# Tap sums of the outer window rows move from TensorE to VectorE: regrouped cells, own-row buffer, apply order and PE schedule

A Trainium2 kernel in raw Bass, reviewed for correctness before it was run.

## The reference

~~~python
import numpy as np
import jax
import jax.numpy as jnp
def _softmax(x, axis=-1):
    return jax.nn.softmax(x, axis=axis)
def _gelu(x):
    return jax.nn.gelu(x, approximate=True)
def _silu(x):
    return jax.nn.silu(x)
def _sigmoid(x):
    return jax.nn.sigmoid(x)
def _layernorm(x, axis=-1, eps=1e-05):
    m = jnp.mean(x, axis=axis, keepdims=True)
    v = jnp.var(x, axis=axis, keepdims=True)
    return (x - m) / jnp.sqrt(v + eps)
def _scatter_add(tgt, idx, src, axis=0):
    return tgt.at[idx].add(src)
def _segment_sum(src, seg, n):
    return jax.ops.segment_sum(src, seg, n)
kernel_name = 'mk_conv_preact_d2_conv_nchw256_r4_79ef8e'
def setup_inputs(seed: int=0):
    np.random.seed(seed)
    _w = jnp.asarray
    def _rec_inputs():
        import jax
        import jax.numpy as jnp
        _gk = jax.random.key(seed)
        x = 7.22e-05 + 1 * jax.random.normal(jax.random.fold_in(_gk, 1), (8, 64, 16, 16), jnp.float32)
        return x
    x = _rec_inputs()
    def _L0_conv_setup():
        import jax, jax.numpy as jnp
        import numpy as np
        N_, C_, H_, W_ = (8, 64, 16, 16)
        HEADS = 8
        KS = 3
        K2 = KS * KS
        OUT = 64
        HD = OUT // HEADS
        STRIDE = 1
        PAD = 1
        def _conv2d(x, w, b):
            out = jax.lax.conv_general_dilated(x, w, (STRIDE, STRIDE), [(PAD, PAD), (PAD, PAD)], dimension_numbers=('NCHW', 'OIHW', 'NCHW'))
            return out + b[None, :, None, None]
        key = jax.random.key(seed)
        ks = jax.random.split(key, 8)
        s = 0.05
        return {'input_features': jax.random.normal(ks[0], (N_, C_, H_, W_), jnp.float32), 'Wq': jax.random.normal(ks[1], (OUT, C_), jnp.float32) * s, 'Wk': jax.random.normal(ks[2], (OUT, C_), jnp.float32) * s, 'Wv': jax.random.normal(ks[3], (OUT, C_), jnp.float32) * s, 'off_w': jax.random.normal(ks[4], (HEADS * K2 * 2, C_, KS, KS), jnp.float32) * 0.01, 'off_b': jnp.zeros((HEADS * K2 * 2,), jnp.float32), 'attn_w': jax.random.normal(ks[5], (HEADS * K2, C_, KS, KS), jnp.float32) * 0.01, 'attn_b': jnp.zeros((HEADS * K2,), jnp.float32), 'Wo': jax.random.normal(ks[6], (OUT, OUT), jnp.float32) * s}
    _L0_conv_all = _L0_conv_setup()
    _L0_conv_in = {k: v for k, v in _L0_conv_all.items() if k in ('Wq', 'Wk', 'Wv', 'off_w', 'off_b', 'attn_w', 'attn_b', 'Wo')}
    del _L0_conv_all
    def _L1_conv_setup():
        import jax, jax.numpy as jnp
        import numpy as np
        from jax import lax
        EPS = 1e-05
        GROUPS = 32
        def conv2d(x, w, padding):
            return lax.conv_general_dilated(x, w, window_strides=(1, 1), padding=[(padding, padding), (padding, padding)], dimension_numbers=('NCHW', 'OIHW', 'NCHW'))
        def group_norm(x, gamma, beta):
            B, C, H, W = x.shape
            xg = x.reshape(B, GROUPS, C // GROUPS, H, W)
            mean = xg.mean(axis=(2, 3, 4), keepdims=True)
            var = xg.var(axis=(2, 3, 4), keepdims=True)
            xn = ((xg - mean) * lax.rsqrt(var + EPS)).reshape(B, C, H, W)
            return xn * gamma[None, :, None, None] + beta[None, :, None, None]
        def top_pool(x):
            return lax.cummax(x, axis=2, reverse=True)
        def left_pool(x):
            return lax.cummax(x, axis=3, reverse=True)
        key = jax.random.key(seed)
        ks = jax.random.split(key, 8)
        B, dim, H, W = (8, 64, 32, 32)
        cdim = 32
        s = lambda fan: 1.0 / np.sqrt(fan)
        return {'x': jax.random.normal(ks[0], (B, dim, H, W), jnp.float32), 'p1_w': jax.random.normal(ks[1], (cdim, dim, 3, 3), jnp.float32) * s(dim * 9), 'p1_b': jnp.zeros((cdim,), jnp.float32), 'p2_w': jax.random.normal(ks[2], (cdim, dim, 3, 3), jnp.float32) * s(dim * 9), 'p2_b': jnp.zeros((cdim,), jnp.float32), 'p_w': jax.random.normal(ks[3], (dim, cdim, 3, 3), jnp.float32) * s(cdim * 9), 'p_gn_g': jnp.ones((dim,), jnp.float32), 'p_gn_b': jnp.zeros((dim,), jnp.float32), 'c1_w': jax.random.normal(ks[4], (dim, dim, 1, 1), jnp.float32) * s(dim), 'gn1_g': jnp.ones((dim,), jnp.float32), 'gn1_b': jnp.zeros((dim,), jnp.float32), 'c2_w': jax.random.normal(ks[5], (dim, dim, 3, 3), jnp.float32) * s(dim * 9), 'c2_b': jnp.zeros((dim,), jnp.float32)}
    _L1_conv_all = _L1_conv_setup()
    _L1_conv_in = {k: v for k, v in _L1_conv_all.items() if k in ('p1_w', 'p1_b', 'p2_w', 'p2_b', 'p_w', 'p_gn_g', 'p_gn_b', 'c1_w', 'gn1_g', 'gn1_b', 'c2_w', 'c2_b')}
    del _L1_conv_all
    return {'x': x, 'L0_conv_Wq': _L0_conv_in['Wq'], 'L0_conv_Wk': _L0_conv_in['Wk'], 'L0_conv_Wv': _L0_conv_in['Wv'], 'L0_conv_off_w': _L0_conv_in['off_w'], 'L0_conv_off_b': _L0_conv_in['off_b'], 'L0_conv_attn_w': _L0_conv_in['attn_w'], 'L0_conv_attn_b': _L0_conv_in['attn_b'], 'L0_conv_Wo': _L0_conv_in['Wo'], 'L1_conv_p1_w': _L1_conv_in['p1_w'], 'L1_conv_p1_b': _L1_conv_in['p1_b'], 'L1_conv_p2_w': _L1_conv_in['p2_w'], 'L1_conv_p2_b': _L1_conv_in['p2_b'], 'L1_conv_p_w': _L1_conv_in['p_w'], 'L1_conv_p_gn_g': _L1_conv_in['p_gn_g'], 'L1_conv_p_gn_b': _L1_conv_in['p_gn_b'], 'L1_conv_c1_w': _L1_conv_in['c1_w'], 'L1_conv_gn1_g': _L1_conv_in['gn1_g'], 'L1_conv_gn1_b': _L1_conv_in['gn1_b'], 'L1_conv_c2_w': _L1_conv_in['c2_w'], 'L1_conv_c2_b': _L1_conv_in['c2_b']}
def reference(x, L0_conv_Wq, L0_conv_Wk, L0_conv_Wv, L0_conv_off_w, L0_conv_off_b, L0_conv_attn_w, L0_conv_attn_b, L0_conv_Wo, L1_conv_p1_w, L1_conv_p1_b, L1_conv_p2_w, L1_conv_p2_b, L1_conv_p_w, L1_conv_p_gn_g, L1_conv_p_gn_b, L1_conv_c1_w, L1_conv_gn1_g, L1_conv_gn1_b, L1_conv_c2_w, L1_conv_c2_b):
    import jax
    import jax.numpy as jnp
    def _L0_conv_ref(input_features, Wq, Wk, Wv, off_w, off_b, attn_w, attn_b, Wo):
        import jax, jax.numpy as jnp
        import numpy as np
        N_, C_, H_, W_ = (8, 64, 16, 16)
        HEADS = 8
        KS = 3
        K2 = KS * KS
        OUT = 64
        HD = OUT // HEADS
        STRIDE = 1
        PAD = 1
        def _conv2d(x, w, b):
            out = jax.lax.conv_general_dilated(x, w, (STRIDE, STRIDE), [(PAD, PAD), (PAD, PAD)], dimension_numbers=('NCHW', 'OIHW', 'NCHW'))
            return out + b[None, :, None, None]
        x = input_features
        N, C, H, W = x.shape
        q = jnp.einsum('oc,nchw->nohw', Wq, x)
        k = jnp.einsum('oc,nchw->nohw', Wk, x)
        v = jnp.einsum('oc,nchw->nohw', Wv, x)
        offsets = _conv2d(x, off_w, off_b)
        aw = jax.nn.sigmoid(_conv2d(x, attn_w, attn_b))
        Ho, Wo_sp = (offsets.shape[2], offsets.shape[3])
        gx_base = jnp.linspace(-1.0, 1.0, Wo_sp)
        gy_base = jnp.linspace(-1.0, 1.0, Ho)
        off = offsets.reshape(N, HEADS, K2, 2, Ho, Wo_sp)
        gx = gx_base[None, None, None, None, :] + off[:, :, :, 0] * (2.0 / W)
        gy = gy_base[None, None, None, :, None] + off[:, :, :, 1] * (2.0 / H)
        xp = (gx + 1.0) * 0.5 * (W - 1)
        yp = (gy + 1.0) * 0.5 * (H - 1)
        x0 = jnp.floor(xp).astype(jnp.int32)
        y0 = jnp.floor(yp).astype(jnp.int32)
        x1 = x0 + 1
        y1 = y0 + 1
        wx1 = xp - x0
        wx0 = 1.0 - wx1
        wy1 = yp - y0
        wy0 = 1.0 - wy1
        vf = v.reshape(N, HEADS, HD, H * W)
        def corner(yi, xi, wgt):
            valid = ((yi >= 0) & (yi < H) & (xi >= 0) & (xi < W)).astype(v.dtype)
            idx = (jnp.clip(yi, 0, H - 1) * W + jnp.clip(xi, 0, W - 1)).reshape(N, HEADS, -1)
            g = jnp.take_along_axis(vf, idx[:, :, None, :], axis=3)
            g = g.reshape(N, HEADS, HD, K2, Ho, Wo_sp)
            return g * (wgt * valid)[:, :, None]
        sampled = corner(y0, x0, wy0 * wx0) + corner(y0, x1, wy0 * wx1) + corner(y1, x0, wy1 * wx0) + corner(y1, x1, wy1 * wx1)
        awr = aw.reshape(N, HEADS, K2, Ho, Wo_sp)
        head_out = jnp.einsum('nhckxy,nhkxy->nhcxy', sampled, awr)
        combined = head_out.reshape(N, OUT, Ho, Wo_sp)
        return jnp.einsum('oc,nchw->nohw', Wo, combined)
    def _L1_conv_ref(x, p1_w, p1_b, p2_w, p2_b, p_w, p_gn_g, p_gn_b, c1_w, gn1_g, gn1_b, c2_w, c2_b):
        import jax, jax.numpy as jnp
        import numpy as np
        from jax import lax
        EPS = 1e-05
        GROUPS = 32
        def conv2d(x, w, padding):
            return lax.conv_general_dilated(x, w, window_strides=(1, 1), padding=[(padding, padding), (padding, padding)], dimension_numbers=('NCHW', 'OIHW', 'NCHW'))
        def group_norm(x, gamma, beta):
            B, C, H, W = x.shape
            xg = x.reshape(B, GROUPS, C // GROUPS, H, W)
            mean = xg.mean(axis=(2, 3, 4), keepdims=True)
            var = xg.var(axis=(2, 3, 4), keepdims=True)
            xn = ((xg - mean) * lax.rsqrt(var + EPS)).reshape(B, C, H, W)
            return xn * gamma[None, :, None, None] + beta[None, :, None, None]
        def top_pool(x):
            return lax.cummax(x, axis=2, reverse=True)
        def left_pool(x):
            return lax.cummax(x, axis=3, reverse=True)
        p1 = jax.nn.relu(conv2d(x, p1_w, 1) + p1_b[None, :, None, None])
        pool1 = top_pool(p1)
        p2 = jax.nn.relu(conv2d(x, p2_w, 1) + p2_b[None, :, None, None])
        pool2 = left_pool(p2)
        p_gn1 = group_norm(conv2d(pool1 + pool2, p_w, 1), p_gn_g, p_gn_b)
        gn1 = group_norm(conv2d(x, c1_w, 0), gn1_g, gn1_b)
        relu1 = jax.nn.relu(p_gn1 + gn1)
        out = jax.nn.relu(conv2d(relu1, c2_w, 1) + c2_b[None, :, None, None])
        return out
    def _gn(v, G=32, eps=1e-05):
        B_, C_, H_, W_ = v.shape
        g = v.reshape(B_, G, C_ // G, H_, W_)
        m = jnp.mean(g, axis=(2, 3, 4), keepdims=True)
        s = jnp.var(g, axis=(2, 3, 4), keepdims=True)
        return ((g - m) / jnp.sqrt(s + eps)).reshape(v.shape)
    def _ln_c(v, eps=1e-06):
        m = jnp.mean(v, axis=1, keepdims=True)
        s = jnp.var(v, axis=1, keepdims=True)
        return (v - m) / jnp.sqrt(s + eps)
    def _ln_t(v, eps=1e-05):
        m = jnp.mean(v, axis=-1, keepdims=True)
        s = jnp.var(v, axis=-1, keepdims=True)
        return (v - m) / jnp.sqrt(s + eps)
    def _to_tokens(v):
        B_, C_, H_, W_ = v.shape
        return v.reshape(B_, C_, H_ * W_).transpose(0, 2, 1)
    def _from_tokens(t, like):
        B_, C_, H_, W_ = like.shape
        return t.transpose(0, 2, 1).reshape(B_, C_, H_, W_)
    x = x + _L0_conv_ref(_gn(x), L0_conv_Wq, L0_conv_Wk, L0_conv_Wv, L0_conv_off_w, L0_conv_off_b, L0_conv_attn_w, L0_conv_attn_b, L0_conv_Wo)
    x = x + _L1_conv_ref(_gn(x), L1_conv_p1_w, L1_conv_p1_b, L1_conv_p2_w, L1_conv_p2_b, L1_conv_p_w, L1_conv_p_gn_g, L1_conv_p_gn_b, L1_conv_c1_w, L1_conv_gn1_g, L1_conv_gn1_b, L1_conv_c2_w, L1_conv_c2_b)
    return x
_drawn_inputs = setup_inputs
def setup_inputs(seed=0):
    import zlib
    import numpy as np
    out = dict(_drawn_inputs(seed))
    spreads = {'L0_conv_off_b': (0.0, 0.1),
     'L0_conv_attn_b': (0.0, 0.8),
     'L1_conv_p1_b': (0.0, 0.481),
     'L1_conv_p2_b': (0.0, 0.746),
     'L1_conv_p_gn_g': (1.0, 0.2),
     'L1_conv_p_gn_b': (0.0, 0.277),
     'L1_conv_gn1_g': (1.0, 0.2),
     'L1_conv_gn1_b': (0.0, 0.1),
     'L1_conv_c2_b': (0.0, 0.1)}
    factors = {'L0_conv_attn_w': 3.18}
    for name, (base, spread) in spreads.items():
        noise = np.random.default_rng([zlib.crc32(name.encode()), seed]).standard_normal(out[name].shape)
        drawn = base * np.exp(spread * noise) if base else spread * noise
        out[name] = jnp.asarray(drawn.astype(out[name].dtype))
    for name, factor in factors.items():
        out[name] = (out[name] * factor).astype(out[name].dtype)
    return out
~~~

## The kernel before

This version passed the check below.

Parts that the change does not touch are left out, as marked.

~~~python
from contextlib import ExitStack
import numpy as np
import concourse.bass as bass
from concourse import mybir
ALU = mybir.AluOpType
ACT = mybir.ActivationFunctionType
F32 = mybir.dt.float32
F32R = mybir.dt.float32r
I32 = mybir.dt.int32
AX_X = mybir.AxisListType.X
N, C, H, W = 8, 64, 16, 16
HEADS, KS = 8, 3
K2 = KS * KS
HD = C // HEADS
CD = 32
P = 128
HALF = N // 2
DUO = 2
HW = H * W
PW = W + 2
NCH = 3 * K2 * HEADS
KHW = K2 * HEADS * W
EPS = 1e-5
LO_ROW = 32
STEP = 0.5 * (W - 1) * (2.0 / W)
CHUNKS = ((0, 2), (2, 4), (6, 4), (10, 4), (14, 2))
NC = len(CHUNKS)
XM = 4
CKM = K2 * XM * HEADS
CXM = XM * HEADS
CVM = XM * C
CONV_BANKS = ((1,), (0, 1), (0, 1), (0, 1), (0,))
WIN = 2
ND = 2 * WIN + 1
PADX = W - 1
VW = W + 2 * PADX
FULL = 2 * (W - 1) + 1
DX = [1, 2, 2, 2, 1]
ROWS = (2, 1, 3, 0, 4)
CELL0 = {2: 0, 1: 5, 3: 10, 0: 15, 4: 18}
CELLS = 21
GROUPS = ((0, 8, 2), (8, 15, 3), (15, 18, 4))
OWN_ROW = 4
APPLY = (4, 2, 1, 3, 0)
RANGES = ((0, 5), (5, 9), (9, PW))
BEFORE = (0, 1, 2, 0, 0)
BETWEEN = (3, 2, 2, 0, 0)
WARM_LOAD, WARM_START, WARM_CHUNK = 14, 18, (0, 0, 0, 16, 10)
WARM_IN = (5, 4, 0)
PARTS = 3
G0, G_IN, G_C1, G_P, NORMS = 0, 1, 3, 5, 7
C_GT = 0
C_GB = C_GT + 2 * P
C_GD = C_GB + P
C_RAMP = C_GD + P
C_ID = C_RAMP + 2 * W - 1
NCONST = C_ID + P
def shape_constants():
    c = np.zeros((P, NCONST), np.float32)
    i = np.arange(P)
    c[i, C_ID + i] = 1
    same_group = (i[:, None] % C) // 2 == (i[None, :] % C) // 2
# ... lines 63 to 66 left out
    c[:, C_RAMP:C_RAMP + 2 * W - 1] = np.arange(1 - W, W)
    return c
def build(nc, x, consts, w_off, w_v, off_bias, w_o, w12, b12, wp, wc1, wc2, vecs, out):
    with ExitStack() as ctx:
        def sb(name, shape, dt=F32):
            return ctx.enter_context(nc.sbuf_tensor(name, shape, dt))
        def sem(name):
            return ctx.enter_context(nc.semaphore(name))
        cst = sb("cst", [P, NCONST])
        x_b = sb("x_b", [P, HALF, HW])
        x_t = sb("x_t", [C, N, HW])
        w12_s = sb("w12_s", [P, K2, C])
        wc1_s = sb("wc1_s", [P, C])
        wc2_s = sb("wc2_s", [P, K2, C])
        wp_s = sb("wp_s", [P, K2, 2, C])
        w_v_s = sb("w_v_s", [P, C])
        bias_s = sb("bias_s", [P, NCH])
        bias_r = sb("bias_r", [P, NCH], F32R)
        ones_r = sb("ones_r", [P, P], F32R)
        u = sb("u", [P, 3 * K2, W, HEADS])
        mod = sb("mod", [P, K2, W, HEADS])
        beyond = sb("beyond", [P, 2 * CKM])
        hat = sb("hat", [P, 2, ND, 2 * CKM])
        wy = sb("wy", [P, ND, CKM])
        prod = sb("prod", [P, CELLS * CKM])
        cell_t = sb("cell_t", [P, 5, P])
        cell = sb("cell", [P, 3, CXM])
        v = sb("v", [P, ND, W + 2 * WIN, C])
        part = sb("part", [P, PARTS, ND, CVM])
        comb_t = sb("comb_t", [P, W // 2, P])
        w_o_s = sb("w_o_s", [P, C])
        edge = sb("edge", [P, CKM])
        vmin = sb("vmin", [P, NC])
        vfar_sum = sb("vfar_sum", [P, NC])
        vflag = sb("vflag", [P, 2, NC])
        vtotal = sb("vtotal", [1, 1])
        vcount = sb("vcount", [1, 1], I32)
        ones = sb("ones", [P, 1])
        warm = sb("warm", [P, 1])
        pow_out = sb("pow_out", [P, 1])
        vfar = part[:, :, :, :].rearrange("p b d s -> p (b d s)")[:, 0:VW * C].rearrange("p (x c) -> p x c", c=C)
        fmove = sb("fmove", [P, 1])
        fcell = sb("fcell", [P, W * HEADS])
        hat_flat = hat[:, :, :, :].rearrange("p b d s -> p (b d s)")
        fdist = hat_flat[:, 0:2 * KHW].rearrange("p (a k q) -> p a k q", a=2, k=K2)
        fprod = hat_flat[:, 2 * KHW:3 * KHW].rearrange("p (k q) -> p k q", k=K2)
        fpart = hat_flat[:, 3 * KHW:3 * KHW + W * C].rearrange("p (x c) -> p x c", c=C)
        far_sum = prod[:, 0:W * C].rearrange("p (x c) -> p x c", c=C)
        far_t = prod[:, W * C:2 * W * C].rearrange("p (j q) -> p j q", q=P)
        vec_s = sb("vec_s", [P, 5])
        b12_s = sb("b12_s", [P, 1])
# ... lines 118 to 123 left out
        neg_b = sb("neg_b", [P, 1])
        w_raw = prod[:, 0:K2 * NCH].rearrange("p (t q) -> p t q", q=NCH)
        with ExitStack() as conv_scope:
            def conv_sb(name, shape, dt=F32R):
                return conv_scope.enter_context(nc.sbuf_tensor(name, shape, dt))
# ... lines 129 to 146 left out
        psum = ctx.enter_context(nc.psum_tensor("bank", [P, 8, 512], F32))
# ... lines 148 to 221 left out
        far_added = sem("far_added")
        v_dram = nc.dram_tensor("v_rows", [P + 2 * (H - 1) * N, W * C], F32, kind="Internal").ap()
        block = ctx.enter_context(nc.Block())
        x_d = x.rearrange("n c h w -> n c (h w)")
        out_d = out.rearrange("(a n) c h w -> n a c (h w)", a=2)
        lo, hi = slice(0, C), slice(C, P)
        def inner(tile, n0, n, part=slice(0, P)):
            return tile[part, n0:n0 + n, 1:H + 1, 1:W + 1]
        def rows_cols(ap):
            return ap.rearrange("p (y x) -> p y x", x=W)
        def pair_stats(s):
            b, q = {G_IN: (5, 0), G_IN + 1: (4, 0), G_C1: (2, HW), G_C1 + 1: (6, HW), G_P: (0, HW),
                    G_P + 1: (4, HW)}[s]
            return bank[b][:, q:q + 3 * DUO]
        def cell_blocks(c, g):
            q0, q1, _ = GROUPS[g]
            cols = (q1 - q0) * CHUNKS[c][1] * HEADS
            n = -(-cols // P)
            return n, cols // n, 2 * g, bank[(2, 3, 2)[g]]
        def cells_ps(c, i):
            cx = CHUNKS[c][1] * HEADS
            if CELL0[i] >= GROUPS[-1][0]:
                return bank[3][:, 2 * P:2 * P + 3 * cx]
            return cell_bank[:, CELL0[i] * cx:(CELL0[i] + 5) * cx]
        R12_BANK, C1_BANK, P_BANK, OUT_BANK = (0, 4), (2, 6), (0, 4), (2, 6)
        def pair_banks(b):
            return psum[:, b:b + 2, 0:HW]
        @block.sync
        def _(sp):
            sp.dma_start(x_b[lo, :, :], x_d[0:HALF].rearrange("n c p -> c n p")).then_inc(ld_x[0], 16)
            sp.dma_start(cst[:, 0:C_GB], consts[:, 0:C_GB]).then_inc(ld_gt, 16)
            sp.dma_start(w_raw[lo], w_off).then_inc(ld_w0[1], 16)
            sp.wait_ge(bias_zero, 1)
            for row in (0, LO_ROW):
                sp.dma_start(bias_s[row:row + 1, :], off_bias).then_inc(ld_w0[2], 16)
            for rows in (lo, hi):
                sp.dma_start(w_v_s[rows, :], w_v).then_inc(ld_w0[0], 16)
            sp.dma_start(w_o_s[:, :], w_o).then_inc(ld_w0[3], 16)
            sp.dma_start(cst[:, C_GB:], consts[:, C_GB:]).then_inc(ld_cst, 16)
            sp.dma_start(vec_s[:, :], vecs).then_inc(ld_vec, 16)
            sp.dma_start(b12_s[:, :], b12).then_inc(ld_vec, 16)
            sp.wait_ge(v_ready, 1)
            for i in (4, 1, 3, 0):
                d = (i - WIN) * N
                dst, src = (slice(0, P - d), slice(d, P)) if d > 0 else (slice(-d, P), slice(0, P + d))
                sp.dma_start(v[dst, i, WIN:WIN + W, :], v[src, WIN, WIN:WIN + W, :]).then_inc(v_moved[i], 16)
            for rows in (lo, hi):
# ... lines 269 to 277 left out
            sp.wait_ge(flag_sb, 1)
            count = sp.value_load(vcount[0:1, 0:1], min_val=0, max_val=2 * NC * P)
            with sp.If(count > 0):
                sp.wait_ge(far_row_done, 1)
# ... lines 282 to 298 left out
        def _(pool):
# ... lines 300 to 308 left out
            nc.gpsimd.tensor_tensor(pow_out[:, :], ones[:, :], half_pow[:, 0:1], ALU.pow).then_inc(pow_warm, 1)
            def rstd(s, cols):
                pool.wait_ge(var_ready, s + 1)
                nc.gpsimd.tensor_tensor(ab[:, s, 2, 0:cols], ab[:, s, 1, 0:cols], half_pow[:, 0:cols],
# ... lines 313 to 320 left out
            nc.gpsimd.memset(wp_s[:, :, :, :], 0.0).then_inc(wp_zero, 1)
            pool.wait_ge(off_ps, NC)
            nc.gpsimd.memset(keep[:, :], 1.0).then_inc(keep_ready, 1)
            pool.wait_ge(keep_ready, 1)
# ... lines 325 to 330 left out
        DVE_IMAGES = 6
# ... lines 332 to 336 left out
        def _(act):
# ... lines 338 to 368 left out
            def copy_offsets(c):
# ... lines 370 to 381 left out
                last.then_inc(u_ready, 1)
            def distances(c, d0, d1):
                x0, w = CHUNKS[c]
                ck = K2 * w * HEADS
                xs = slice(x0, x0 + w)
                act.wait_ge(u_ready, c + 1)
                if d0 == 0:
                    nc.scalar.activation(mod[:, :, xs, :], u[:, 2 * K2:, xs, :], ACT.Sigmoid).then_inc(mod_ready, 1)
                    if c >= 2:
                        act.wait_ge(hat_used, c - 1)
                for d in range(d0, d1):
                    nc.scalar.activation(
                        hat[:, c % 2, d, 0:2 * ck].rearrange("p (k x h) -> p k x h", x=w, h=HEADS),
                        u[:, 0:2 * K2, xs, :], ACT.Abs, bias=float(WIN - d), scale=STEP).then_inc(dist_done, 1)
            def hats(c):
                ck = K2 * CHUNKS[c][1] * HEADS
                act.wait_ge(dist_done, ND * (c + 1))
                nc.scalar.activation(beyond[:, 0:2 * ck], hat[:, c % 2, WIN, 0:2 * ck], ACT.Relu, bias=-float(WIN),
                                     accum_out=vfar_sum[:, c:c + 1]).then_inc(far_test, 1)
# ... lines 401 to 403 left out
            def copy_sums(c, g):
                n, size, b0, bank_ps = cell_blocks(c, g)
                act.wait_ge(tap_ps, len(GROUPS) * c + g + 1)
                if c:
                    act.wait_ge(cell_ps, len(GROUPS) * (c - 1) + g + 1)
                nc.scalar.activation(cell_t[0:size, b0:b0 + n, :],
                                     bank_ps[0:size, 0:n * P].rearrange("p (b q) -> p b q", q=P),
                                     ACT.Copy).then_inc(cell_ts, 1)
            def evacuate(c):
                x0, w = CHUNKS[c]
                act.wait_ge(part_used, ND * (c + 1))
                nc.scalar.activation(comb_t[:, x0 // 2:(x0 + w) // 2, :],
                                     comb_bank[:, 0:w * C].rearrange("p (j q) -> p j q", q=P),
                                     ACT.Copy).then_inc(comb_ts, 1)
            copy_high(2)
            copy_offsets(0)
            distances(0, 0, ND)
            hats(0)
            copy_values()
            copy_offsets(1)
            distances(1, 0, 1)
            for c in range(NC):
                if c:
                    evacuate(c - 1)
                    if c + 1 < NC:
                        distances(c + 1, 0, 1)
                for g in range(len(GROUPS)):
                    copy_sums(c, g)
                    if c + 1 < NC:
                        distances(c + 1, g + 1, g + 2)
                if c + 1 < NC:
                    distances(c + 1, ND - 1, ND)
                    hats(c + 1)
                if c + 2 < NC:
                    copy_offsets(c + 2)
            evacuate(NC - 1)
            def branches(g):
                act.wait_ge(r12_ps, g + 1)
                both = pair_banks(R12_BANK[g])
                if g:
                    act.wait_ge(scanned, 1)
                nc.scalar.activation(r12[:, 1], both[hi], ACT.Relu, bias=b12_s[hi, 0:1]).then_inc(r12_ready, 1)
                if g:
                    act.wait_ge(scanned, 2)
                nc.scalar.activation(r12[:, 0].rearrange("p r (x y) -> p r y x", y=H),
                                     both[lo].rearrange("p r (y x) -> p r y x", x=W), ACT.Relu,
                                     bias=b12_s[lo, 0:1]).then_inc(r12_ready, 1)
            def affine_c(g):
                act.wait_ge(norm_ready, g + 2)
                for r in range(2):
# ... lines 454 to 471 left out
            for n in range(1, HALF, 2):
                act.wait_ge(res_ready, n + 1)
                for half, rows in enumerate((lo, hi)):
                    act.dma_start(out_d[n, half], res[rows, n, :]).then_inc(stored, 16)
        @block.vector
        def _(ve):
            steps = [0]
            def tick(ins):
                steps[0] += 1
                ins.then_inc(step, 1)
                return steps[0]
            def link(ins):
                ve.wait_ge(step, tick(ins))
            def norm_stats(s, views):
                cols = len(views)
# ... lines 487 to 495 left out
                last.then_inc(stats_in, 1)
            def variance(s, cols, stat):
                ve.wait_ge(stats_ps, s + 1)
                link(nc.vector.tensor_copy(ab[:, s, 0:2, 0:cols], stat.rearrange("p (n t) -> p t n", t=2)))
                link(nc.vector.tensor_tensor(sq[:, s, 0:cols], ab[:, s, 0, 0:cols], ab[:, s, 0, 0:cols], ALU.mult))
                nc.vector.scalar_tensor_tensor(ab[:, s, 1, 0:cols], ab[:, s, 1, 0:cols], EPS, sq[:, s, 0:cols],
                                               ALU.add, ALU.subtract).then_inc(var_ready, 1)
            def pair_variance(s):
                ve.wait_ge(stats_ps, s + 1)
# ... lines 505 to 507 left out
                nc.vector.scalar_tensor_tensor(ab[:, s, 1, 0:DUO], means[:, 1], EPS, sq[:, s, 0:DUO],
                                               ALU.add, ALU.add).then_inc(var_ready, 1)
                link(nc.vector.tensor_copy(ab[:, s, 0, 0:DUO], means[:, 0]))
            def affine(s, cols, gamma=None, beta=None, extra=None):
                ve.wait_ge(rstd_ready, s + 1)
                scale, shift = ab[:, s, 2, 0:cols], ab[:, s, 3, 0:cols]
# ... lines 514 to 520 left out
            def far_displacements():
# ... lines 522 to 552 left out
                ROW, CELL = 5, 8
                per_row = ROW + FULL * CELL
                ve.wait_ge(part_used, ND * NC)
                first = run(0, [lambda: nc.vector.memset(vfar[:, :, :], 0.0),
                                lambda: nc.vector.memset(far_sum, 0.0)])
# ... lines 558 to 571 left out
                for par in range(2):
                    add_input(par, 0, CHUNKS[-1][0] // 2).then_inc(far_added, 1)
                ve.wait_ge(far_added, 2)
            def add_input(par, j0, j1):
# ... lines 576 to 588 left out
            norm_stats(G0, [x_b[:, n, :] for n in range(HALF)])
            variance(G0, N, bank[7][:, 0:2 * N])
            ve.wait_ge(ld_w0[1], 32)
            ve.wait_ge(zeroed, 2)
# ... lines 593 to 597 left out
            for n in range(DVE_IMAGES):
                to, image, scale, shift = image_parts(n)
                nc.vector.tensor_scalar(to, image, scale, shift, ALU.mult, ALU.add).then_inc(g_ready, 1)
            ve.wait_ge(g_ready, N)
            for r, (xa, xb) in enumerate(RANGES):
                nc.vector.tensor_copy(g_pair[lo, xa:xb], g_t[:, xa:xb]).then_inc(g_high, 1)
                ve.wait_ge(g_high, r + 1)
# ... lines 605 to 611 left out
            nc.vector.tensor_copy(w_v_pair[lo, :], w_v_s[lo, :])
            link(nc.vector.tensor_copy(w_v_cross[:, :], w_v_s[:, :]))
            nc.vector.tensor_tensor(w_v_cross[hi, :], w_v_s[hi, :], w_v_cross[hi, :].bitcast(F32),
                                    ALU.subtract).then_inc(w_pair_ready, 1)
            applied = [0]
            def chunk(c):
                x0, w = CHUNKS[c]
                cx = w * HEADS
                ck = K2 * cx
                cv = w * C
                def product(i):
                    nd, d0, q0 = 2 * DX[i] + 1, WIN - DX[i], CELL0[i]
                    return nc.vector.tensor_tensor(
                        prod[:, 0:K2 * CELLS * cx].rearrange("p (k q s) -> p q k s", k=K2, s=cx)[:, q0:q0 + nd],
                        hat[:, c % 2, d0:d0 + nd, 0:ck].rearrange("p d (k s) -> p d k s", s=cx),
                        wy[:, i:i + 1, 0:ck].rearrange("p d (k s) -> p d k s", s=cx).to_broadcast([P, nd, K2, cx]),
                        ALU.mult)
                def apply(i):
                    nd = 2 * DX[i] + 1
                    n = applied[0]
                    applied[0] += 1
                    if c == 0:
                        if i == WIN:
                            ve.wait_ge(v_ready, 1)
                        else:
                            ve.wait_ge(v_moved[i], 16)
                    if n >= PARTS:
                        ve.wait_ge(part_used, n - PARTS + 1)
                    if i == OWN_ROW:
                        ve.wait_ge(step, own_sum)
                        weights = cell[:, 0:nd, 0:cx]
                    else:
                        last_group = CELL0[i] >= GROUPS[-1][0]
                        ve.wait_ge(cell_ps, len(GROUPS) * c + (3 if last_group else 2))
                        weights = cells_ps(c, i).rearrange("p (d q) -> p d q", d=nd)
                    xa = x0 + WIN - DX[i]
                    v0 = v[:, i, xa:xa + w, :]
                    moved = bass.AP(v0.tensor, v0.offset, [v0.ap[0], [C, nd], [HD, cx], [1, HD]])
                    nc.vector.tensor_tensor(part[:, n % PARTS, 0:nd, 0:cv].rearrange("p d (q e) -> p d q e", e=HD),
                                            moved, weights.unsqueeze(3).to_broadcast([P, nd, cx, HD]),
                                            ALU.mult).then_inc(part_ready, 1)
                ve.wait_ge(hat_ready, c + 1)
                ve.wait_ge(mod_ready, c + 1)
                if c:
                    ve.wait_ge(step, last_made[0])
                made_wy = tick(nc.vector.tensor_tensor(
                    wy[:, :, 0:ck].rearrange("p d (k q) -> p d k q", k=K2),
                    hat[:, c % 2, :, ck:2 * ck].rearrange("p d (k q) -> p d k q", k=K2),
                    mod[:, :, x0:x0 + w, :].rearrange("p k x h -> p k (x h)").unsqueeze(1).to_broadcast(
                        [P, ND, K2, cx]), ALU.mult))
                nc.vector.tensor_tensor_reduce(out=edge[:, 0:ck], in0=hat[:, c % 2, WIN, 0:ck],
                                               in1=hat[:, c % 2, WIN, ck:2 * ck], scale=1.0, scalar=2.0,
                                               op0=ALU.add, op1=ALU.min, accum_out=vmin[:, c:c + 1])
                ve.wait_ge(step, made_wy)
                for i in ROWS[:-1]:
                    product(i).then_inc(prod_ready, 1)
                product(OWN_ROW).then_inc(hat_used, 1)
                ve.wait_ge(hat_used, c + 1)
                if c == NC - 1:
                    window_test()
                q0 = CELL0[OWN_ROW]
                own_sum = tick(nc.vector.tensor_reduce(
                    cell[:, :, 0:cx],
                    prod[:, 0:K2 * CELLS * cx].rearrange("p (k q s) -> p q s k", k=K2, s=cx)[:, q0:q0 + 3], AX_X,
                    ALU.add))
                for m, i in enumerate(APPLY[:-1]):
                    if c and m == ND - 2:
                        residual(c - 1)
                    apply(i)
                if c == NC - 1:
                    ve.wait_ge(flag_ps, 1)
                    link(nc.vector.tensor_reduce(vtotal[:, :], bank[1][0:1, 0:2 * NC], AX_X, ALU.add))
                    nc.vector.tensor_copy(vcount[:, :], vtotal[:, :]).then_inc(flag_sb, 1)
                apply(APPLY[-1])
            def window_test():
                ve.wait_ge(far_test, NC)
                nc.vector.tensor_scalar(vflag[:, 0, :], vmin[:, :], 0.0, None, ALU.is_le)
                nc.vector.tensor_scalar(vflag[:, 1, :], vfar_sum[:, :], 0.0, None, ALU.is_gt).then_inc(flag_in, 1)
            last_made = [0]
            for c in range(NC):
                chunk(c)
                last_made[0] = steps[0]
            ve.wait_ge(flag_sb, 1)
            count = ve.value_load(vcount[0:1, 0:1], min_val=0, max_val=2 * NC * P)
            with ve.If(count > 0):
                far_displacements()
            residual(NC - 1).then_inc(x1_ready, 1)
            def x1_stats(g):
                norm_stats(G_IN + g, [x1[:, DUO * g + j, :] for j in range(DUO)])
            def first_input(g):
                s = G_IN + g
                ve.wait_ge(rstd_ready, s + 1)
# ... lines 704 to 720 left out
            def reverse(ap):
                n = ap.ap[-1][1]
                return bass.AP(ap.tensor, ap.offset + n - 1, [ap.ap[0], [-1, n]])
            def pools(g):
                for k, b in enumerate((1, 0)):
                    ve.wait_ge(r12_ready, 2 * g + k + 1)
                    nc.vector.tensor_tensor_scan(reverse(maxima[:, b].rearrange("p r q -> p (r q)")),
# ... lines 728 to 730 left out
                ve.wait_ge(scanned, 2 * (g + 1))
                for r, rows in enumerate((lo, hi)):
                    nc.vector.tensor_tensor(pooled[rows, g, 1:H + 1, 1:W + 1],
                                            maxima[:, 0, r].rearrange("p (x y) -> p y x", y=H),
                                            rows_cols(maxima[:, 1, r]), ALU.add).then_inc(pooled_ready, 1)
            def p_stats(g):
                ve.wait_ge(p_ps, g + 1)
# ... lines 738 to 740 left out
            def both_branches(g):
# ... lines 742 to 745 left out
                for r in range(2):
                    nc.vector.scalar_tensor_tensor(pre[:, DUO * g + r, :], pair_banks(P_BANK[g])[:, r],
                                                   ab[:, s, 2, r:r + 1], c_aff[:, DUO * g + r, :], ALU.mult,
                                                   ALU.add).then_inc(pre_ready, 1)
                n = DUO * g + 1
                ve.wait_ge(pre_ready, n + 1)
                nc.vector.tensor_scalar(inner(g2, n, 1)[:, 0], rows_cols(pre[:, n, :]), ab[:, s, 3, 1:2], 0.0,
                                        ALU.add, ALU.max).then_inc(g2_half, 1)
            def results(g):
                ve.wait_ge(o_ps, g + 1)
                for k in range(DUO):
                    n = DUO * g + k
                    nc.vector.scalar_tensor_tensor(res[:, n, :], pair_banks(OUT_BANK[g])[:, k], neg_b[:, 0:1],
                                                   x1_b[:, n, :], ALU.max, ALU.add).then_inc(res_ready, 1)
            c1_stats(0)
            pools(0)
# ... lines 762 to 778 left out
        def _(pe):
            ident = cst[:, C_ID:C_ID + P]
            def group_means(s, cols, out_ap, mats):
                pe.wait_ge(stats_in, s + 1)
                for i, m in enumerate(mats):
# ... lines 784 to 797 left out
            pe.wait_ge(zeroed, 2)
            keep_warm(WARM_LOAD, bank[0][:, :])
            pe.wait_ge(ld_gt, 16)
            group_means(G0, HALF, bank[7], (C_GT, C_GT + P))
            keep_warm(WARM_START, bank[0][:, :])
            def values():
                pe.wait_ge(w_pair_ready, 3)
                for ready in (g_low, g_copied):
                    pe.wait_ge(ready, len(RANGES))
                for x in range(W):
                    for src, w in ((g_pair, w_v_pair), (g_cross, w_v_cross)):
                        last = nc.tensor.matmul(bank[4 + x // 4][:, (x % 4) * P:(x % 4 + 1) * P].rearrange(
                            "p (a c) -> p a c", c=C), src[:, x + 1, 1:H + 1, :].rearrange("p y n -> p (y n)"),
                            w[:, :].unsqueeze(1).to_broadcast([P, 2, C]), start=(src is g_pair),
                            stop=(src is g_cross))
                last.then_inc(v_ps, 1)
            def column_ps(c, j):
                if c == 0:
                    return bank[1 + j][:, j * NCH:(j + 1) * NCH]
                return bank[CONV_BANKS[c][j // 2]][:, (j % 2) * NCH:(j % 2 + 1) * NCH]
            def pair_taps(c, j):
                x = CHUNKS[c][0] + j
                if j == 0:
                    last_column = min(sum(CHUNKS[c]) + 2, PW - 1)
                    ranges = 1 + sum(xb <= last_column for _, xb in RANGES)
                    for ready in (g_low, g_copied):
                        pe.wait_ge(ready, ranges)
                if c and j == (2 if c == 1 else 0):
                    pe.wait_ge(u_ready, c)
                for t in range(2 * KS):
                    ky, single = t // 2, t % 2
                    nc.tensor.matmul(column_ps(c, j), g_pair[:, x + 2 * single, ky:ky + H, :].rearrange("p y n -> p (y n)"),
                                     w_pair[:, t, :], start=(t == 0), stop=False)
            def cross_taps(c, j):
                x = CHUNKS[c][0] + j
                for t in range(K2):
                    ky, kx = t // KS, t % KS
                    nc.tensor.matmul(column_ps(c, j), g_cross[:, x + kx, ky:ky + H, :].rearrange("p y n -> p (y n)"),
                                     w_cross[:, t, :], start=False, stop=False)
                last = nc.tensor.matmul(column_ps(c, j), ones_r[:, :], bias_r[:, :], start=False, stop=True)
                if j == CHUNKS[c][1] - 1:
                    last.then_inc(off_ps, 1)
            def conv_column(c, j):
                pair_taps(c, j)
                cross_taps(c, j)
            def tap_sum(c, g):
                q0, _, rows = GROUPS[g]
                n, size, _, out_ps = cell_blocks(c, g)
                cx = CHUNKS[c][1] * HEADS
                pe.wait_ge(prod_ready, (len(ROWS) - 1) * c + rows)
                for b in range(n):
                    for t in range(K2):
                        at = (t * CELLS + q0) * cx + b * size
                        last = nc.tensor.matmul(out_ps[0:size, b * P:(b + 1) * P], prod[:, at:at + size], ident,
                                                start=(b == 0 and t == 0), stop=(b == n - 1 and t == K2 - 1),
                                                is_transpose=True)
                last.then_inc(tap_ps, 1)
            def cells_back(c, g):
                q0, q1, _ = GROUPS[g]
                n, size, b0, _ = cell_blocks(c, g)
                cx = CHUNKS[c][1] * HEADS
                pe.wait_ge(cell_ts, len(GROUPS) * c + g + 1)
                out_ps = cells_ps(c, 0) if g == len(GROUPS) - 1 else cell_bank[:, q0 * cx:q1 * cx]
                for b in range(n):
                    last = nc.tensor.transpose(out_ps[:, b * size:(b + 1) * size], cell_t[0:size, b0 + b, :],
                                               cst[0:size, C_ID:C_ID + size])
                last.then_inc(cell_ps, 1)
            def row_sum(c, m):
                w, i = CHUNKS[c][1], APPLY[m]
                n = ND * c + m
                nd = 2 * DX[i] + 1
                pe.wait_ge(part_ready, n + 1)
                for d in range(nd):
                    for j in range(w // 2):
                        last = nc.tensor.matmul(comb_bank[:, j * P:(j + 1) * P], part[:, n % PARTS, d, j * P:(j + 1) * P], ident,
                                                start=(m == 0 and d == 0 and j == 0),
                                                stop=(m == ND - 1 and d == nd - 1 and j == w // 2 - 1),
                                                is_transpose=True)
                last.then_inc(part_used, 1)
            def project(out_banks, src, j0, j1, done):
                for par in range(2):
                    rows = slice(par * C, (par + 1) * C)
                    for half in range(2):
                        last = nc.tensor.matmul(
                            out_banks[par][half * C:(half + 1) * C, j0 * C:j1 * C], w_o_s[rows, :],
                            src[rows, j0:j1, :].rearrange("p j (y n) -> p j y n", n=N)[
                                :, :, :, half * HALF:(half + 1) * HALF], start=True, stop=True)
                last.then_inc(done, 1)
            def y0(c):
                x0, w = CHUNKS[c]
                pe.wait_ge(comb_ts, c + 1)
                project(y0_banks, comb_t, x0 // 2, (x0 + w) // 2, y0_ps)
            pe.wait_ge(w_high, 2)
            pe.wait_ge(w_pair_ready, 2)
            pe.wait_ge(ld_cst, 16)
            for j in range(CHUNKS[0][1]):
                pair_taps(0, j)
            pe.wait_ge(w_high, 3)
            pe.wait_ge(w_split, 2)
            for j in range(CHUNKS[0][1]):
                cross_taps(0, j)
            conv_column(1, 0)
            conv_column(1, 1)
            values()
            conv_column(1, 2)
            conv_column(1, 3)
            pe.wait_ge(v_ready, 1)
            pe.wait_ge(ld_w0[3], 16)
            pending = [(c, j) for c in range(2, NC) for j in range(CHUNKS[c][1])]
            for c in range(NC):
                for k in range(BEFORE[c]):
                    conv_column(*pending.pop(0))
                if WARM_CHUNK[c]:
                    pe.wait_ge(u_ready, NC)
                    keep_warm(WARM_CHUNK[c], bank[0][:, :])
                tap_sum(c, 0)
                tap_sum(c, 1)
                cells_back(c, 0)
                tap_sum(c, 2)
                cells_back(c, 1)
                cells_back(c, 2)
                if c:
                    y0(c - 1)
                if c == NC - 1:
                    pe.wait_ge(flag_in, 1)
                    nc.tensor.matmul(bank[1][0:1, 0:2 * NC], ones[:, :],
                                     vflag[:, :, :].rearrange("p a c -> p (a c)"), start=True,
                                     stop=True).then_inc(flag_ps, 1)
                for m in range(ND):
                    if m < BETWEEN[c]:
                        conv_column(*pending.pop(0))
                    if c == NC - 1 and m == ND - 1:
                        pe.wait_ge(flag_sb, 1)
                        count = pe.value_load(vcount[0:1, 0:1], min_val=0, max_val=2 * NC * P)
                    row_sum(c, m)
            y0(NC - 1)
            with pe.If(count > 0):
                pe.wait_ge(far_ts, 1)
                for j in range(W // 2):
                    last = nc.tensor.transpose(bank[j // 4][:, (j % 4) * P:(j % 4 + 1) * P],
                                               far_sum[:, 2 * j:2 * j + 2, :].rearrange("p x c -> p (x c)"), ident)
                last.then_inc(far_tp, 1)
                pe.wait_ge(far_ts, 2)
                project(y0_banks, far_t, 0, W // 2, far_y)
            keep_warm(WARM_IN[0], bank[0][:, :])
            group_mean(G_IN)
            keep_warm(WARM_IN[1], bank[0][:, :])
            group_mean(G_IN + 1)
            keep_warm(WARM_IN[2], bank[0][:, :])
            def image(ap):
                return ap.rearrange("p (y x) -> p y x", x=W)
            def window(tile, rows, n, t):
                ky, kx = t // KS, t % KS
                return tile[rows, n, ky:ky + H, kx:kx + W]
            def branch_conv(g, between):
                for t in range(K2):
                    if t in between:
                        group_mean(between[t])
                    for r, rows in enumerate((lo, hi)):
                        for b in range(2):
                            for k in range(2):
                                cols = slice(b * C + k * CD, b * C + (k + 1) * CD)
                                last = nc.tensor.matmul(image(bank[R12_BANK[g] + r][cols, 0:HW]),
                                                        w12_s[rows, t, b * CD:(b + 1) * CD],
                                                        window(g1, rows, DUO * g + k, t),
                                                        start=(t == 0), stop=(t == K2 - 1))
                last.then_inc(r12_ps, 1)
            def skip_conv(g):
                for r, rows in enumerate((lo, hi)):
                    for k in range(2):
                        last = nc.tensor.matmul(image(bank[C1_BANK[g] + r][k * C:(k + 1) * C, 0:HW]), wc1_s[rows, :],
                                                window(g1, rows, DUO * g + k, K2 // 2), start=True, stop=True)
                last.then_inc(c_ps, 1)
# ... lines 971 to 1004 left out
_LAYOUT = ("x", "consts", "w_off", "w_v", "off_bias", "w_o", "w12", "b12", "wp", "wc1", "wc2", "vecs")
def kernel(**inputs):
# ... lines 1007 to 1033 left out
    for name in _LAYOUT:
        t = _np.ascontiguousarray(arrays[name])
        feed[f"in_{name}"] = t
        args.append(nc.dram_tensor(f"in_{name}", t.shape, _mybir.dt.from_np(t.dtype), kind="ExternalInput").ap())
    args.append(nc.dram_tensor("out_0", (N, C, H, W), F32, kind="ExternalOutput").ap())
# ... lines 1039 to 1041 left out
~~~

## The change

The deformable-convolution loop sums nine taps for 21 cells per chunk. Row 0's three cells used to go through a third TensorE transpose group with its own copy and return trip. They now join row 4's cells on VectorE, where a pairwise in-place tree replaces the strided `tensor_reduce`. TensorE and ScalarE keep two groups per chunk. VectorE applies rows 4 and 0 first, so it has work while the remaining cells make their trip through PSUM.

~~~diff
--- before.py
+++ after.py
@@ -24,8 +24,9 @@
 LO_ROW = 32
 STEP = 0.5 * (W - 1) * (2.0 / W)
 CHUNKS = ((0, 2), (2, 4), (6, 4), (10, 4), (14, 2))
 NC = len(CHUNKS)
+APPLY = ((4, 0, 2, 1, 3),) * (NC - 1) + ((4, 2, 1, 3, 0),)
 XM = 4
 CKM = K2 * XM * HEADS
 CXM = XM * HEADS
 CVM = XM * C
@@ -38,11 +39,12 @@
 DX = [1, 2, 2, 2, 1]
 ROWS = (2, 1, 3, 0, 4)
 CELL0 = {2: 0, 1: 5, 3: 10, 0: 15, 4: 18}
 CELLS = 21
-GROUPS = ((0, 8, 2), (8, 15, 3), (15, 18, 4))
-OWN_ROW = 4
-APPLY = (4, 2, 1, 3, 0)
+GROUPS = ((0, 8, 2), (8, 15, 3))
+SUMMED = 15
+OWN_ROWS = ROWS[3:]
+OWN = CELLS - SUMMED
 RANGES = ((0, 5), (5, 9), (9, PW))
 BEFORE = (0, 1, 2, 0, 0)
 BETWEEN = (3, 2, 2, 0, 0)
 WARM_LOAD, WARM_START, WARM_CHUNK = 14, 18, (0, 0, 0, 16, 10)
@@ -88,10 +90,10 @@
         beyond = sb("beyond", [P, 2 * CKM])
         hat = sb("hat", [P, 2, ND, 2 * CKM])
         wy = sb("wy", [P, ND, CKM])
         prod = sb("prod", [P, CELLS * CKM])
-        cell_t = sb("cell_t", [P, 5, P])
-        cell = sb("cell", [P, 3, CXM])
+        cell_t = sb("cell_t", [P, 4, P])
+        cell = sb("cell", [P, OWN, CXM])
         v = sb("v", [P, ND, W + 2 * WIN, C])
         part = sb("part", [P, PARTS, ND, CVM])
         comb_t = sb("comb_t", [P, W // 2, P])
         w_o_s = sb("w_o_s", [P, C])
@@ -236,13 +238,11 @@
         def cell_blocks(c, g):
             q0, q1, _ = GROUPS[g]
             cols = (q1 - q0) * CHUNKS[c][1] * HEADS
             n = -(-cols // P)
-            return n, cols // n, 2 * g, bank[(2, 3, 2)[g]]
+            return n, cols // n, 2 * g, bank[2 + g]
         def cells_ps(c, i):
             cx = CHUNKS[c][1] * HEADS
-            if CELL0[i] >= GROUPS[-1][0]:
-                return bank[3][:, 2 * P:2 * P + 3 * cx]
             return cell_bank[:, CELL0[i] * cx:(CELL0[i] + 5) * cx]
         R12_BANK, C1_BANK, P_BANK, OUT_BANK = (0, 4), (2, 6), (0, 4), (2, 6)
         def pair_banks(b):
             return psum[:, b:b + 2, 0:HW]
@@ -431,9 +431,9 @@
                     copy_sums(c, g)
                     if c + 1 < NC:
                         distances(c + 1, g + 1, g + 2)
                 if c + 1 < NC:
-                    distances(c + 1, ND - 1, ND)
+                    distances(c + 1, len(GROUPS) + 1, ND)
                     hats(c + 1)
                 if c + 2 < NC:
                     copy_offsets(c + 2)
             evacuate(NC - 1)
@@ -636,14 +636,13 @@
                         else:
                             ve.wait_ge(v_moved[i], 16)
                     if n >= PARTS:
                         ve.wait_ge(part_used, n - PARTS + 1)
-                    if i == OWN_ROW:
+                    if i in OWN_ROWS:
                         ve.wait_ge(step, own_sum)
-                        weights = cell[:, 0:nd, 0:cx]
+                        weights = cell[:, CELL0[i] - SUMMED:CELL0[i] - SUMMED + nd, 0:cx]
                     else:
-                        last_group = CELL0[i] >= GROUPS[-1][0]
-                        ve.wait_ge(cell_ps, len(GROUPS) * c + (3 if last_group else 2))
+                        ve.wait_ge(cell_ps, len(GROUPS) * (c + 1))
                         weights = cells_ps(c, i).rearrange("p (d q) -> p d q", d=nd)
                     xa = x0 + WIN - DX[i]
                     v0 = v[:, i, xa:xa + w, :]
                     moved = bass.AP(v0.tensor, v0.offset, [v0.ap[0], [C, nd], [HD, cx], [1, HD]])
@@ -662,28 +661,31 @@
                 nc.vector.tensor_tensor_reduce(out=edge[:, 0:ck], in0=hat[:, c % 2, WIN, 0:ck],
                                                in1=hat[:, c % 2, WIN, ck:2 * ck], scale=1.0, scalar=2.0,
                                                op0=ALU.add, op1=ALU.min, accum_out=vmin[:, c:c + 1])
                 ve.wait_ge(step, made_wy)
-                for i in ROWS[:-1]:
+                for i in ROWS[:3]:
                     product(i).then_inc(prod_ready, 1)
-                product(OWN_ROW).then_inc(hat_used, 1)
+                product(OWN_ROWS[0])
+                product(OWN_ROWS[1]).then_inc(hat_used, 1)
                 ve.wait_ge(hat_used, c + 1)
                 if c == NC - 1:
                     window_test()
-                q0 = CELL0[OWN_ROW]
-                own_sum = tick(nc.vector.tensor_reduce(
-                    cell[:, :, 0:cx],
-                    prod[:, 0:K2 * CELLS * cx].rearrange("p (k q s) -> p q s k", k=K2, s=cx)[:, q0:q0 + 3], AX_X,
-                    ALU.add))
-                for m, i in enumerate(APPLY[:-1]):
+                taps = prod[:, 0:K2 * CELLS * cx].rearrange("p (k s) -> p k s", k=K2)[:, :, SUMMED * cx:]
+                link(nc.vector.tensor_tensor(taps[:, 0:4], taps[:, 0:4], taps[:, 4:8], ALU.add))
+                link(nc.vector.tensor_tensor(taps[:, 0:2], taps[:, 0:2], taps[:, 2:4], ALU.add))
+                link(nc.vector.tensor_tensor(taps[:, 0], taps[:, 0], taps[:, 1], ALU.add))
+                own_sum = tick(nc.vector.tensor_tensor(cell[:, :, 0:cx],
+                                                       taps[:, 0].rearrange("p (q s) -> p q s", s=cx),
+                                                       taps[:, 8].rearrange("p (q s) -> p q s", s=cx), ALU.add))
+                for m, i in enumerate(APPLY[c][:-1]):
                     if c and m == ND - 2:
                         residual(c - 1)
                     apply(i)
                 if c == NC - 1:
                     ve.wait_ge(flag_ps, 1)
                     link(nc.vector.tensor_reduce(vtotal[:, :], bank[1][0:1, 0:2 * NC], AX_X, ALU.add))
                     nc.vector.tensor_copy(vcount[:, :], vtotal[:, :]).then_inc(flag_sb, 1)
-                apply(APPLY[-1])
+                apply(APPLY[c][-1])
             def window_test():
                 ve.wait_ge(far_test, NC)
                 nc.vector.tensor_scalar(vflag[:, 0, :], vmin[:, :], 0.0, None, ALU.is_le)
                 nc.vector.tensor_scalar(vflag[:, 1, :], vfar_sum[:, :], 0.0, None, ALU.is_gt).then_inc(flag_in, 1)
@@ -843,9 +845,9 @@
             def tap_sum(c, g):
                 q0, _, rows = GROUPS[g]
                 n, size, _, out_ps = cell_blocks(c, g)
                 cx = CHUNKS[c][1] * HEADS
-                pe.wait_ge(prod_ready, (len(ROWS) - 1) * c + rows)
+                pe.wait_ge(prod_ready, 3 * c + rows)
                 for b in range(n):
                     for t in range(K2):
                         at = (t * CELLS + q0) * cx + b * size
                         last = nc.tensor.matmul(out_ps[0:size, b * P:(b + 1) * P], prod[:, at:at + size], ident,
@@ -856,15 +858,15 @@
                 q0, q1, _ = GROUPS[g]
                 n, size, b0, _ = cell_blocks(c, g)
                 cx = CHUNKS[c][1] * HEADS
                 pe.wait_ge(cell_ts, len(GROUPS) * c + g + 1)
-                out_ps = cells_ps(c, 0) if g == len(GROUPS) - 1 else cell_bank[:, q0 * cx:q1 * cx]
+                out_ps = cell_bank[:, q0 * cx:q1 * cx]
                 for b in range(n):
                     last = nc.tensor.transpose(out_ps[:, b * size:(b + 1) * size], cell_t[0:size, b0 + b, :],
                                                cst[0:size, C_ID:C_ID + size])
                 last.then_inc(cell_ps, 1)
             def row_sum(c, m):
-                w, i = CHUNKS[c][1], APPLY[m]
+                w, i = CHUNKS[c][1], APPLY[c][m]
                 n = ND * c + m
                 nd = 2 * DX[i] + 1
                 pe.wait_ge(part_ready, n + 1)
                 for d in range(nd):
@@ -912,13 +914,11 @@
                     keep_warm(WARM_CHUNK[c], bank[0][:, :])
                 tap_sum(c, 0)
                 tap_sum(c, 1)
                 cells_back(c, 0)
-                tap_sum(c, 2)
-                cells_back(c, 1)
-                cells_back(c, 2)
                 if c:
                     y0(c - 1)
+                cells_back(c, 1)
                 if c == NC - 1:
                     pe.wait_ge(flag_in, 1)
                     nc.tensor.matmul(bank[1][0:1, 0:2 * NC], ones[:, :],
                                      vflag[:, :, :].rearrange("p a c -> p (a c)"), start=True,
~~~

## The check

The check is the build for the chip, then a run in the instruction-level simulator with its race detector on. The run must end, and the outputs must be finite and agree with the reference within bounds. The ways it can end:

A. it passes
B. a data race: two accesses to the same memory (SBUF, PSUM or DRAM) that nothing orders, a PSUM bank conflict among them
C. a semaphore race: a wait that different increments can meet, or an increment or clear that is not ordered with a wait and can change what the wait sees
D. deadlock or hang: instructions wait on each other for ever, whether the build finds the cycle, the simulator stops, or the run times out
E. NaN or inf turns up in an output or on the way
F. wrong values: finite, but they differ from the reference by more than the check allows
G. a read of memory that was never written or still holds another tile's data, or an access out of bounds
H. the build refuses the kernel: no space, an operand or instruction that the hardware rules do not allow, or a check of the builder such as low-precision accumulation
I. the chip stops the program with an error

## The review, before the run

**In-place tree on `prod` beside TensorE reads.** This place deserves the least trust, because VectorE now writes `prod` while `tap_sum` may still be reading it.
- `taps` starts at `SUMMED * cx`, so it touches only cells 15..20 of each tap.
- For cx=32, group 0 reads 2×128 columns from cell 0, which ends at cell 8. Group 1 reads 2×112 columns from cell 8, which ends at cell 15.
- For cx=16 the reads are 128 and 112 columns, with the same ends. The bytes are disjoint.
- The earlier version already wrote some cells of `prod` while others were being read, so strided disjointness is not new to the detector.

**Order inside the tree.**
- `product(OWN_ROWS[0])` has no increment. `product(OWN_ROWS[1]).then_inc(hat_used, 1)` follows it on the same engine, and VectorE waits for `hat_used` at c+1.
- The passing version relied on the same in-order completion for `vflag[:, 0, :]` and `vmin`.
- Each of the three in-place adds is wrapped in `link`, which waits for its own tick. `own_sum` is waited for by every apply in `OWN_ROWS`.
- The tree covers taps 0–3 + 4–7, then 0–1 + 2–3, then 0 + 1, then + 8. All nine are counted once.

**`prod` reused by the next chunk.** An apply of row 2, 1 or 3 waits for `cell_ps` at `len(GROUPS) * (c + 1)`. The last of those increments comes from `cells_back(c, 1)`, which follows both tap sums on TensorE. The reads have therefore ended before chunk c+1 writes.

**`cell`.**
- It is now [P, 6, 32]. Row 0 takes slots 0..2 and row 4 takes 3..5, matching `CELL0` 15 and 18.
- Only `0:cx` is read, and all of it is written.
- In chunks 0–3 its readers are n=5c and 5c+1. Apply 5c+4 waits for `part_used` at 5c+2, so both have finished before the next write.
- In the last chunk row 0 comes last, and no later chunk overwrites `cell`.

**Semaphore counts.**
- `prod_ready` rises by 3 per chunk. The waits are 3c+2 (rows 2 and 1 cover cells 0..9; group 0 needs 0..7) and 3c+3.
- `tap_ps`, `cell_ts` and `cell_ps` each rise by 2 per chunk, and every shown wait uses `len(GROUPS)`.
- `dist_done` still gets five per chunk: d=0, then 1 and 2 beside the copies, then `distances(c + 1, 3, 5)`.
- `part_ready` and `part_used` stay at five per chunk. Both engines index `APPLY[c]`, so `nd` agrees, and `start`/`stop` in `row_sum` still mark the first and last matmul.

**PSUM.**
- Group 0 uses bank 2 and group 1 uses bank 3. `cells_back(c, g)` waits for the ScalarE copy before the next chunk can refill that bank.
- `cell_t` blocks are 0–1 and 2–3, which fit its four. Reuse waits for `cell_ps` of the previous chunk.
- `cell_bank` holds 15×32=480 columns. VectorE reads it only after both returns.
- The next return into `cell_bank` follows `tap_sum(c+1, 0)`, which waits for products issued after all applies of chunk c.

**Moved `y0(c - 1)`.**
- It now runs before `cells_back(c, 1)` and waits for `comb_ts`. ScalarE performs `evacuate(c - 1)` before both copies of chunk c, so no cycle appears.
- It still precedes `row_sum(c, 0)`, so `comb_bank` is not overwritten while being read.
- `residual(c - 2)` ran in chunk c−1, before the products that TensorE has already waited for.

**Deadlock.**
- In chunks 0–3, applies 4 and 0 need only `part_used` counts from the previous chunk. The third apply needs at most 5c, which is all of chunk c−1.
- In chunk 0, row 0 waits for `v_moved[0]`, the last of four DMAs that SP issues without waiting on VectorE. This costs time only.

**Build, space and numerics.** `cell_t` shrinks by 512 bytes per partition and `cell` grows by 384. The new operands have at most two free dims. Open slices and integer indices on views are already used elsewhere. The sums stay fp32 and only their order changes.

**Not visible.** The definitions of `cell_bank` and `y0_banks`, and `residual`, are omitted. They are unchanged, and shown bank use is consistent with separate banks.

Chances: A 90%, B 4%, C 1%, D 1%, E 0.5%, F 1.5%, G 0.5%, H 1%, I 0.5%.
Forecast: A

## The result

The version passed the check.

## An earlier try

An earlier version of this change deadlocked:

~~~text
DeadlockException: Deadlock detected!
simulate(): machine quiescent with 59 timeline(s) still parked — deadlock:
  core 0 I-1160: parked on DeviceAcquire { device: Engine { engine: PE, component: WAIT_STAGE }, role: OTHER, parts: DeviceParts { mask: 65535, mode: 0 } }
  core 0 I-1160: parked on SemWait { wait: SyncWait { sync_type: semaphore, id: 144, ant_name: Some("prod_ready"), wait_mode: sem_ge_imm, wait_value: Some(5), wait_reg: None }, receive_overhead_ns: 29 }
  core 0 I-1161: parked on DeviceAcquire { device: Engine { engine: PE, component: WAIT_STAGE }, role: OTHER, parts: DeviceParts { mask: 65535, mode: 0 } }
  core 0 I-1162: parked on DeviceAcquire { device: Engine { engine: PE, component: WAIT_STAGE }, role: OTHER, parts: DeviceParts { mask: 65535, mode: 0 } }
  core 0 I-1163: parked on DeviceAcquire { device: Engine { engine: PE, component: WAIT_STAGE }, role: OTHER, parts: DeviceParts { mask: 65535, mode: 0 } }
  core 0 I-1164: parked on DeviceAcquire { device: Engine { engine: PE, component: WAIT_STAGE }, role: OTHER, parts: DeviceParts { mask: 65535, mode: 0 } }
[cut]
~~~

From that version to this one:

~~~diff
--- before.py
+++ after.py
@@ -426,19 +426,19 @@
                 if c:
                     evacuate(c - 1)
                     if c + 1 < NC:
                         distances(c + 1, 0, 1)
                 for g in range(len(GROUPS)):
                     copy_sums(c, g)
                     if c + 1 < NC:
                         distances(c + 1, g + 1, g + 2)
                 if c + 1 < NC:
-                    distances(c + 1, ND - 1, ND)
+                    distances(c + 1, len(GROUPS) + 1, ND)
                     hats(c + 1)
                 if c + 2 < NC:
                     copy_offsets(c + 2)
             evacuate(NC - 1)
             def branches(g):
                 act.wait_ge(r12_ps, g + 1)
                 both = pair_banks(R12_BANK[g])
                 if g:
                     act.wait_ge(scanned, 1)
~~~

## Why

**The distance count, which decided the earlier try.** `hats(c)` on ScalarE opens with `act.wait_ge(dist_done, ND * (c + 1))`, and each pass of the loop inside `distances`, one per d, adds one to `dist_done`.
- Chunk 0 gives five through `distances(0, 0, ND)`. Chunk 1 gets d=0 before the loop, then d=1 and d=2 from the two passes over `GROUPS`.
- With three groups, d=3 came from the third pass. With two, the earlier try went straight to `distances(c + 1, ND - 1, ND)`, which is d=4 only.
- `dist_done` then stood at 5 + 4 = 9, while `hats(1)` waits for 10. ScalarE waited for an increment that no instruction made.
- In code order, VectorE's `chunk(1)` starts with `ve.wait_ge(hat_ready, c + 1)`, ahead of its products. TensorE's `tap_sum(1, 0)` waits for `prod_ready` at 3·1 + 2 = 5, and chunk 0 gave only 3.
- So TensorE waited for VectorE's products, VectorE for the hats, and ScalarE for the missing d=3. The dump shows the TensorE end: `prod_ready` with `wait_value: Some(5)`.

The passing version differs by one line, `distances(c + 1, len(GROUPS) + 1, ND)`. It issues d=3 and d=4 and brings the count to 10. Lowering the wait to four per chunk would not have been a repair: `hat[:, 1, 3]` would have been read unwritten in chunk 1 (not run).

**The product count.** `for i in ROWS[:3]` gives three increments per chunk, and `tap_sum` waits for `3 * c + rows`. Had the old factor `len(ROWS) - 1` stayed, group 1 of chunk 1 would wait for 4 + 3 = 7 with only 6 made before the applies that need its result: a hang (not run).

**The in-place tree beside TensorE.** TensorE reads cells 0..14 of each tap, and `taps` starts at `SUMMED * cx`, which is cell 15. At cx=32, group 1 reads 2×112 columns from cell 8 and ends exactly there. A `SUMMED` one cell lower would put VectorE's writes into group 1's columns while TensorE may still be reading them (not run).

Inside the tree, each add that feeds another is wrapped in `link`. The applies of both rows wait for `own_sum`. The `hat_used` wait follows the last product, and so covers the one without an increment.

**Reuse of `prod` and of the cell bank.** The applies of rows 2, 1 and 3 wait for `len(GROUPS) * (c + 1)` on `cell_ps`. The last of these increments comes from `cells_back(c, 1)`, behind both tap sums. The next chunk's products follow those applies on VectorE, and the next `cells_back` depends on those products.

**Apply order.** VectorE and TensorE both index `APPLY[c]`, so `nd` and `DX` agree. Leaving one side on a single order would make TensorE read three blocks where five were written, or five where three were (not run).

**The moved `y0(c - 1)`.** It waits for `comb_ts` at c. ScalarE raises that in `evacuate(c - 1)`, ahead of both copies of chunk c. `evacuate` needs only the row sums of chunk c−1, which TensorE issued earlier.

**Not settled.** The dump is cut before any ScalarE or VectorE wait, and the lines that raise `hat_ready` are left out. The middle of the chain is therefore read from code. The one-line difference between the hang and the pass supports it. Whether the new split is faster is not shown.

## On a chip

The pass says nothing about time on a chip, so whether moving row 0's sums to VectorE pays there is open; no run shown measures it. The Trainium skill's page on VectorE warns that a same-engine read after write with nothing between can be stale on silicon; the code's `link` calls, the `hat_used` wait and the applies' wait for `own_sum` cover the new adds, but no chip run is shown.

## The review in hindsight

The review was right, and its line on `dist_done` is the one that mattered most: "five per chunk: d=0, then 1 and 2 beside the copies, then `distances(c + 1, 3, 5)`". That count is exactly where the earlier try failed, with four instead of five. Counting the increments from the loop bounds, with `len(GROUPS)` now 2, closed the question.

It named the in-place tree as the place deserving least trust. That was a fair choice for a race, and the cell arithmetic closed it. The more fragile spot was a counter outside the sums: the number of groups also paced ScalarE's distance work. The review checked that in a single line without remarking that the group count had a second use.

The products, `part_used` and `cell_ps` counts in the review agree with the code and with the pass.

## What to carry to other kernels

When a change alters the length of a list, find every loop over it, including loops that carry unrelated work as filler. In the earlier try, dropping a group also dropped one distance, and by the code ScalarE waited for 10 with 9 made. Recount each semaphore per trip as increments against waits, and derive the remainder of split work from the list's length instead of a fixed last index. In a deadlock dump, the printed wait may be the far end of a chain, so follow it back to the increment that no instruction makes.
